# A change to a kernel

A Trainium2 kernel in raw Bass. Each change is traced through the code before it is run; then its result is given, and at the end why.

## The inputs

From the reference program:

~~~python
kernel_name = 'mk_flamingo_gated_d1_seqx_r2_ac3e38'
~~~

The reference program's inputs, by name, type and shape:

~~~text
x: float32 [2, 2048, 512]
ctx_768: float32 [2, 77, 384]
mask_BxS2_bf1: bool [2, 77]
g_xattn: float32 [1]
g_ffn: float32 [1]
L0_xattn_Wq: float32 [512, 512]
L0_xattn_Wk: float32 [384, 512]
L0_xattn_Wv: float32 [384, 512]
L0_xattn_Wo: float32 [512, 512]
L0_ffn_clip_x: float32 [1]
L0_ffn_clip_down: float32 [1]
L0_ffn_w_gate: float32 [1408, 512]
L0_ffn_w_up: float32 [1408, 512]
L0_ffn_w_down: float32 [512, 1408]
~~~

## The kernel

This version passes the check below. Parts that the changes do not touch are left out, as marked.

~~~python
from contextlib import ExitStack
import concourse.bass as bass
from concourse import mybir
F32 = mybir.dt.float32
F32R = mybir.dt.float32r
BF16 = mybir.dt.bfloat16
I8 = mybir.dt.int8
I32 = mybir.dt.int32
U8 = mybir.dt.uint8
ACT = mybir.ActivationFunctionType
ALU = mybir.AluOpType
X = mybir.AxisListType.X
RMAX = bass.bass_isa.ReduceOp.max
P = 128
B = 2
S = 2048
D = 512
KD = D // P
C = 384
KC = C // P
M = 77
H = 16
HD = D // H
HG = P // HD
NT = B * S // P
I = 1408
KI = I // P
HH = H // 2
HW = HH * M
GW = HG * M
KB = -(-HW // P)
VW = HD + 1
G = 512
TG = G // P
WC = -(-I // D)
NG = B * S // G
NS = 4
EPS = 1e-5
QMAX = 127.0
SCALE = HD ** -0.5
def heads_of(k):
    return P * k // M, (min(P * k + P, HW) - 1) // M
SLOT0 = [sum(heads_of(j)[1] - heads_of(j)[0] + 1 for j in range(k)) for k in range(KB + 1)]
ROWS = [min(P, HW - P * k) for k in range(KB)]
CHUNKS = [(0, 4), (4, 8), (8, 2 * KB)]
def flamingo_block(nc, x, ctx_in, mask, g_xattn, g_ffn, Wq, Wk, Wv, Wo, clip_x, clip_down,
# ... lines 47 to 49 left out
    h_spill = nc.dram_tensor("h_spill", [NS * TG, P, KI * P], F32, kind="Internal").ap()
    top = ExitStack()
    with top:
        def tensors(stack):
            def sb(name, shape, dt=F32):
                return stack.enter_context(nc.sbuf_tensor("sb_" + name, shape, dt))
            def pb(name, shape, dt=F32):
                return stack.enter_context(nc.psum_tensor("ps_" + name, shape, dt))
            def sem(name):
                return stack.enter_context(nc.semaphore(name))
            return sb, pb, sem
        sb, _, sem = tensors(top)
# ... lines 62 to 72 left out
        minus = sb("minus", [P, 1])
        step = sb("step", [P, 1])
        gates = sb("gates", [P, 4])
        tg = sb("tg", [P, 2])
        sig = sb("sig", [P, 2])
        attn = ExitStack()
        with attn:
            sb, _, sem = tensors(attn)
            wq_hi = sb("wq_hi", [P, KD, D], F32R)
            wq_lo = sb("wq_lo", [P, KD, D], F32R)
            xT_hi = [sb(f"xT_hi{i}", [P, KD, 2 * P], F32R) for i in range(2)]
            xT_lo = [sb(f"xT_lo{i}", [P, KD, 2 * P], F32R) for i in range(2)]
            q_hi = [sb("q_hi0", [P, KD, 2 * P], F32R)]
            q_lo = [sb("q_lo0", [P, KD, 2 * P], F32R)]
            q_hi.append(sb("q_hi1", [P, KD, 2 * P], F32R))
            q_lo.append(sb("q_lo1", [P, KD, 2 * P], F32R))
            wo_hi = sb("wo_hi", [P, KD, D], F32R)
            wo_lo = sb("wo_lo", [P, KD, D], F32R)
            k_hi = sb("k_hi", [P, B, KD, GW], F32R)
            k_lo = sb("k_lo", [P, B, KD, GW], F32R)
            vblk = sb("vblk", [P, B, 2, SLOT0[KB], VW])
            work = ExitStack()
            with work:
                sb, pb, sem = tensors(work)
                sg_e = sb("sg_e", [P, 2])
                sg_1 = sb("sg_1", [P, 2])
                xn = sb("xn", [P, D])
                prob = [sb(f"prob{i}", [P, 2, HW]) for i in range(2)]
                pT = sb("pT", [P, 2 * KB, P])
                o_sb = sb("o_sb", [P, D])
                oT_hi = sb("oT_hi", [P, KD, P], F32R)
                oT_lo = sb("oT_lo", [P, KD, P], F32R)
# ... lines 105 to 129 left out
                LATE = NT - 2 * (KC + KD)
# ... lines 131 to 165 left out
                g_zero = sem("g_zero")
# ... lines 167 to 176 left out
                v_klo = sem("v_klo")
# ... lines 178 to 180 left out
                a_khi = sem("a_khi")
# ... lines 182 to 195 left out
                v_qlo = sem("v_qlo")
# ... lines 197 to 209 left out
                a_qhi = sem("a_qhi")
# ... lines 211 to 223 left out
                NW = 2 * KI
                def span(n, size=1):
                    return bass.ds(n, size)
                def runs(n, last):
                    return not isinstance(n, int) or 0 <= n < last
                def wait(eng, sem_, value):
                    if not isinstance(value, int) or value > 0:
                        eng.wait_ge(sem_, value)
                def last_tile(m):
                    return isinstance(m, int) and m == NT - 1
                def oT(m):
                    if last_tile(m):
                        return xT_hi[0][:, :, 0:P], xT_lo[0][:, :, 0:P]
                    return oT_hi[:, :, :], oT_lo[:, :, :]
                def y_bank(m):
                    if last_tile(m):
                        return p_q[:, :, :].rearrange("p i n -> p (i n)")
                    return p_y[:, :]
                def row(n):
                    return x1[:, span(n), :].rearrange("p a d -> p (a d)")
                def tile_slots(eng, slot):
                    for n in range(4):
                        slot(n, n)
                    with eng.Fori(1, 5) as i:
                        for t in range(4):
                            slot(i * 4 + t, t)
                    for n in range(20, NT + 4):
                        slot(n, n % 4)
                block = work.enter_context(nc.Block("attention"))
                @block.sync
                def _(sp):
                    def weights(k):
                        return k.rearrange("(k p) n -> p k n", p=P)
                    def rows(w):
                        if w:
                            sp.wait_ge(v_wi8, w)
                        src = (w_gate if w < KI else w_up)[w % KI * P:(w % KI + 1) * P, :]
                        sp.dma_start(w_in[:, :], src).then_inc(d_w, 16)
# ... lines 262 to 269 left out
                    sp.wait_ge(v_v, 2 * B)
                    sp.wait_ge(g_zero, 9)
                    for k in range(KB):
                        head0, head1 = heads_of(k)
# ... lines 274 to 283 left out
                def _(pool):
                    def deviation(n, t):
                        mv, rs, nb = mv1[t % 2], rs1[t % 2], nb1[t % 2]
                        wait(pool, v_st, n + 1)
                        wait(pool, g_nb, n)
                        wait(pool, a_xn, n - 1)
                        pool.tensor_tensor(ve[:, :], mv[:, 1:2], eps[:, :], ALU.add).then_inc(g_self, 1)
                        pool.tensor_tensor(nmean[:, :], mv[:, 0:1], minus[:, :], ALU.mult).then_inc(g_self, 1)
                        wait(pool, g_self, 3 * n + 2)
                        pool.tensor_tensor(rs[:, :], ve[:, :], mhalf[:, :], ALU.pow).then_inc(g_self, 1)
                        wait(pool, g_self, 3 * n + 3)
                        pool.tensor_tensor(nb[:, :], nmean[:, :], rs[:, :], ALU.mult).then_inc(g_nb, 1)
                    def deviation2(m):
                        wait(pool, v_st2, m + 1)
                        wait(pool, g_nb2, m)
                        pool.tensor_tensor(ve2[:, :], mvt[:, 1:2], eps[:, :], ALU.add).then_inc(g_self2, 1)
                        pool.tensor_tensor(nmean2[:, :], mvt[:, 0:1], minus[:, :], ALU.mult).then_inc(g_self2, 1)
                        wait(pool, g_self2, 3 * m + 2)
                        pool.tensor_tensor(rs2[:, span(m)], ve2[:, :], mhalf[:, :], ALU.pow).then_inc(g_self2, 1)
                        wait(pool, g_self2, 3 * m + 3)
                        pool.tensor_tensor(nb2[:, span(m)], nmean2[:, :], rs2[:, span(m)], ALU.mult)\
                            .then_inc(g_nb2, 1)
                    def slot(n, t):
                        if runs(n + 5, NT):
                            deviation(n + 5, t + 5)
                        if runs(n - 3, NT):
                            deviation2(n - 3)
                        if runs(n, NW):
                            wait(pool, v_wam, n + 1)
                            wait(pool, v_wi8, n + 1)
                            wait(pool, t_wT, n)
                            pool.tensor_tensor(swgu[:, span(n)], w_am[:, :], step[:, :], ALU.mult).then_inc(g_sc, 1)
                            pool.tensor_copy(w_bf[:, :], w_i8[:, :]).then_inc(g_wbf, 1)
                    pool.memset(identf[:, :], 0.0).then_inc(g_zero, 1)
                    pool.wait_ge(g_zero, 1)
                    pool.affine_select(out=identf[:, :], in_=identf[:, :], compare_op=ALU.not_equal, fill=1.0,
                                       base=0, pattern=[[-1, P]], channel_multiplier=1).then_inc(g_id, 1)
                    pool.iota(ramp_i[:, :, :], [[0, B], [-1, M]], M, 0).then_inc(g_zero, 1)
                    pool.memset(mhalf[:, :], -0.5).then_inc(g_zero, 1)
                    pool.memset(eps[:, :], EPS).then_inc(g_zero, 1)
                    pool.memset(minus[:, :], -1.0).then_inc(g_zero, 1)
                    pool.memset(step[:, :], 1.0 / QMAX).then_inc(g_zero, 1)
                    pool.memset(k_hi[:, :, :, :].bitcast(F32), 0.0).then_inc(g_zero, 1)
                    pool.memset(k_lo[:, :, :, :].bitcast(F32), 0.0).then_inc(g_zero, 1)
                    pool.memset(vblk[:, :, :, :, :], 0.0).then_inc(g_zero, 1)
                    pool.wait_ge(g_zero, 9)
                    for n in range(5):
                        deviation(n, n)
                    tile_slots(pool, slot)
                @block.scalar
                def _(act):
                    def normalise(n, t):
                        wait(act, g_nb, n + 1)
                        wait(act, t_x, n)
                        act.activation(xn[:, :], x1[:, span(n), :].rearrange("p a d -> p (a d)"), ACT.Identity,
                                       bias=nb1[t % 2][:, :], scale=rs1[t % 2][:, :]).then_inc(a_xn, 1)
                    def x_part(n, t):
                        wait(act, t_x, n + 1)
                        wait(act, t_q, n - t % 2 - 2)
                        act.copy(xT_hi[t // 2][:, :, t % 2 * P:(t % 2 + 1) * P], p_x[:, :, :]).then_inc(a_xhi, 1)
                    def q_part(m, t):
                        wait(act, t_q, m + 1)
                        wait(act, t_s, 2 * (m - t % 2) - 4)
                        act.copy(q_hi[t // 2][:, t % 2 * 2:t % 2 * 2 + 2, :], p_q[:, :, :]).then_inc(a_qhi, 1)
                    def slot(n, t):
                        if runs(n - 2, NT):
                            wait(act, t_oT, n - 1)
                            if not last_tile(n - 2):
                                wait(act, t_y, n - 2)
                            act.copy(oT(n - 2)[0], p_x[:, :, :]).then_inc(a_ohi, 1)
                        if isinstance(n, int) and n == 1:
                            act.wait_ge(l_v, 16 * SLOT0[KB])
                        for c, (k0, k1) in enumerate(CHUNKS):
                            if c == 2 and runs(n - 4, NT):
                                wait(act, g_nb2, n - 3)
                                wait(act, v_xmax, n - 4)
                                act.activation(xabs[:, :], row(n - 4), ACT.Abs, bias=nb2[:, span(n - 4)],
                                               scale=rs2[:, span(n - 4)]).then_inc(a_abs, 1)
                            if runs(n - 1, NT):
                                wait(act, t_p, 3 * (n - 1) + c + 1)
                                wait(act, t_o, 2 * (n - 1) - (c == 0))
                                act.copy(pT[:, k0:k1, :], p_p[c % 2][:, 0:k1 - k0, :]).then_inc(a_p, 1)
                        if runs(n - 1, NW):
                            wait(act, t_wT, n)
                            w = n - 1
                            act.copy(wgu[:, span(w // KI), :, span(w % KI * P, P)]
                                     .rearrange("p a k i -> p (a k) i"),
                                     p_x[:, :, 0:P // 2].bitcast(BF16)).then_inc(a_wT, 1)
                        for half in range(2):
                            if runs(n, NT):
                                wait(act, v_sub, 2 * n + half + 1)
                                act.activation(prob[t % 2][:, half, :], prob[t % 2][:, half, :], ACT.Exp,
                                               scale=SCALE).then_inc(a_exp, 1)
                            if half == 0 and runs(n + 2, NT):
                                q_part(n + 2, (t + 2) % 4)
                        if runs(n + 4, NT):
                            x_part(n + 4, t)
                        if runs(n + 5, NT):
                            normalise(n + 5, t + 5)
                        if isinstance(n, int) and n == 1:
                            act.wait_ge(l_wo, 16)
                            act.copy(wo_hi[:, :, :], wo_raw).then_inc(a_wo, 1)
                            act.wait_ge(t_v, B)
                            act.wait_ge(v_wq, 1)
                            act.dma_start(x1[:, 12:NT - KD, :], x_v[:, 12:NT - KD, :]).then_inc(l_x[4], 16)
                        if isinstance(n, int) and n == 2:
                            act.wait_ge(v_wo, 1)
                            act.dma_start(x1[:, NT - KD:NT, :], x_v[:, NT - KD:NT, :]).then_inc(l_x[5], 16)
                    def bcast(a):
                        return a.rearrange("(a n) -> a n", a=1).broadcast_to([P, 1])
                    act.dma_start(mask_u[:, :, :], mask.rearrange("(a b) m -> a b m", a=1)
                                  .broadcast_to([P, B, M])).then_inc(l_mask, 16)
# ... lines 396 to 400 left out
                    normalise(0, 0)
                    x_part(0, 0)
                    normalise(1, 1)
                    act.wait_ge(l_wq, 16)
                    act.copy(wq_hi[:, :, :], wq_raw).then_inc(a_wq, 1)
                    x_part(1, 1)
                    normalise(2, 2)
                    act.wait_ge(l_small, 64)
                    act.activation(tg[:, :], gates[:, 0:2], ACT.Tanh).then_inc(a_tg, 1)
                    act.activation(sg_e[:, :], gates[:, 2:4], ACT.Exp, scale=-1.0).then_inc(a_tg, 1)
                    act.wait_ge(t_k, 2)
                    act.wait_ge(g_zero, 7)
                    for j in range(HG):
                        for i in range(2):
                            act.copy(k_hi[HD * j:HD * j + HD, :, 2 * i:2 * i + 2, M * j:M * j + M],
                                     p_k[HD * j:HD * j + HD, i, :, 0:B * M]
                                     .rearrange("p g (b m) -> p b g m", b=B)).then_inc(a_khi, 1)
                    q_part(0, 0)
                    x_part(2, 2)
                    normalise(3, 3)
                    q_part(1, 1)
                    x_part(3, 3)
                    normalise(4, 4)
                    tile_slots(act, slot)
                @block.vector
                def _(dve):
                    def stats(n):
                        dve.bn_stats(bn1[:, :], x1[:, span(n), :].rearrange("p a d -> p (a d)")).then_inc(v_bn, 1)
                    def stats_end(n, t):
                        dve.bn_aggr(mv1[t % 2][:, :], bn1[:, :]).then_inc(v_st, 1)
                    def stats_both(n):
                        wait(dve, v_st, n)
                        stats(n)
                        wait(dve, v_bn, n + 1)
                        wait(dve, g_nb, n - 1)
                        stats_end(n, n)
                    def x_part(n, t):
                        wait(dve, a_xhi, n + 1)
                        wait(dve, t_q, n - t % 2 - 2)
                        cols = slice(t % 2 * P, (t % 2 + 1) * P)
                        dve.tensor_tensor(xT_lo[t // 2][:, :, cols], p_x[:, :, :],
                                          xT_hi[t // 2][:, :, cols].bitcast(F32), ALU.subtract).then_inc(v_xlo, 1)
                    def q_part(m, t):
                        wait(dve, a_qhi, m + 1)
                        wait(dve, t_s, 2 * (m - t % 2) - 4)
                        chunks = slice(t % 2 * 2, t % 2 * 2 + 2)
                        dve.tensor_tensor(q_lo[t // 2][:, chunks, :], p_q[:, :, :],
                                          q_hi[t // 2][:, chunks, :].bitcast(F32), ALU.subtract).then_inc(v_qlo, 1)
                    def half_scores():
                        return p_s[:, :, 0:GW].rearrange("p g (h m) -> p g h m", h=HG)
                    def scores_max(n, half):
                        wait(dve, t_s, 2 * n + half + 1)
                        wait(dve, v_sub, 2 * n + half)
                        dve.tensor_reduce(smax[:, half, :].rearrange("p (g h) -> p g h", g=2), half_scores(), X,
                                          ALU.max).then_inc(v_max, 1)
                    def scores_sub(n, t, half):
                        wait(dve, v_max, 2 * n + half + 1)
                        wait(dve, t_p, 3 * (n - 1))
                        dve.tensor_tensor(
                            prob[t % 2][:, half, :].rearrange("p (g h m) -> p g h m", g=2, h=HG), half_scores(),
                            smax[:, half, :].rearrange("p (g h) -> p g h", g=2).unsqueeze(3)
                            .broadcast_to([P, 2, HG, M]), ALU.subtract).then_inc(v_sub, 1)
                    def outputs_rec(n, half):
                        wait(dve, t_o, 2 * n + half + 1)
                        wait(dve, v_o, 2 * n + half)
                        dve.reciprocal(rden[:, half, :], p_o[:, :, HD]).then_inc(v_rec, 1)
                    def outputs_norm(n, half):
                        wait(dve, v_rec, 2 * n + half + 1)
                        wait(dve, t_oT, n)
                        dve.tensor_tensor(o_sb[:, half * HH * HD:(half + 1) * HH * HD]
                                          .rearrange("p (h d) -> p h d", h=HH), p_o[:, :, 0:HD],
                                          rden[:, half, :].unsqueeze(2).broadcast_to([P, HH, HD]), ALU.mult)\
                           .then_inc(v_o, 1)
                    def out_part(m):
                        wait(dve, a_ohi, m + 1)
                        if not last_tile(m):
                            wait(dve, t_y, m)
                        o_hi, o_lo = oT(m)
                        dve.tensor_tensor(o_lo, p_x[:, :, :], o_hi.bitcast(F32), ALU.subtract).then_inc(v_olo, 1)
                    def slot(n, t):
                        if isinstance(n, int) and n == NT + 1:
# ... lines 482 to 523 left out
                        if isinstance(n, int) and n == 2:
                            dve.wait_ge(a_wo, 1)
                            dve.tensor_tensor(wo_lo[:, :, :], wo_raw, wo_hi[:, :, :].bitcast(F32),
                                              ALU.subtract).then_inc(v_wo, 1)
                        if runs(n - 4, NT):
                            wait(dve, a_abs, n - 3)
                            dve.tensor_reduce(xmax[:, span(n - 4)], xabs[:, :], X, ALU.max).then_inc(v_xmax, 1)
                        if runs(n + 2, NT):
                            q_part(n + 2, (t + 2) % 4)
# ... lines 533 to 553 left out
                    def self_done(k):
                        dve.wait_ge(v_mask, k)
                    dve.wait_ge(g_id, 1)
                    dve.tensor_copy(identb[:, :], identf[:, :]).then_inc(idb, 1)
                    dve.wait_ge(l_mask, 16 * (1 + B))
                    dve.wait_ge(g_zero, 2)
                    dve.tensor_copy(keep[:, :, :], mask_u[:, :, :]).then_inc(v_mask, 1)
                    dve.tensor_copy(ramp[:, :, :], ramp_i[:, :, :]).then_inc(v_mask, 1)
# ... lines 562 to 571 left out
                    self_done(8)
                    dve.tensor_tensor(first[:, :, :], first[:, :, :], keep[:, :, :], ALU.mult).then_inc(v_mask, 1)
                    dve.tensor_tensor(keepT[:, :], keepT[:, :], none[0:M, :], ALU.add).then_inc(v_mask, 1)
                    dve.wait_ge(l_x[0], 16)
                    for n in range(2):
                        stats_both(n)
                    def by_chunk(a):
                        return a[:, :, :].unsqueeze(1).broadcast_to([P, KC, B, M])
# ... lines 580 to 582 left out
                    self_done(10)
                    dve.tensor_tensor(pick, cT, by_chunk(first), ALU.mult).then_inc(v_mask, 1)
                    dve.tensor_tensor(cK, cT, by_chunk(keep), ALU.mult).then_inc(v_mask, 1)
                    self_done(11)
# ... lines 587 to 590 left out
                    self_done(14)
                    dve.tensor_tensor(cK, cK, pick, ALU.add).then_inc(v_ck, 1)
                    x_part(0, 0)
                    dve.wait_ge(a_wq, 1)
                    dve.tensor_tensor(wq_lo[:, :, :], wq_raw, wq_hi[:, :, :].bitcast(F32),
                                      ALU.subtract).then_inc(v_wq, 1)
                    x_part(1, 1)
                    dve.wait_ge(l_x[1], 16)
                    stats_both(2)
                    dve.wait_ge(g_zero, 8)
                    for j in range(HG):
                        for i in range(2):
                            rows, cols = slice(HD * j, HD * j + HD), slice(M * j, M * j + M)
                            dve.wait_ge(a_khi, 2 * j + i + 1)
                            dve.tensor_tensor(k_lo[rows, :, 2 * i:2 * i + 2, cols],
                                              p_k[rows, i, :, 0:B * M].rearrange("p g (b m) -> p b g m", b=B),
                                              k_hi[rows, :, 2 * i:2 * i + 2, cols].bitcast(F32),
                                              ALU.subtract).then_inc(v_klo, 1)
                    dve.wait_ge(a_tg, 2)
                    for b in range(B):
                        dve.wait_ge(t_v, b + 1)
                        dve.tensor_scalar(v_sb[:, b, :, 0:HD], p_v[b][0:M, :].rearrange("p (h d) -> p h d", h=H),
                                          tg[0:M, 0:1], keepT[:, b:b + 1], ALU.mult, ALU.mult).then_inc(v_v, 1)
                        dve.tensor_copy(v_sb[:, b, :, HD], keepT[:, b:b + 1].broadcast_to([M, H])).then_inc(v_v, 1)
                    dve.wait_ge(v_v, 2 * B)
                    dve.memset(p_p[1][:, 0, :], 0.0).then_inc(v_zero, 1)
                    q_part(0, 0)
                    stats_both(3)
                    x_part(2, 2)
# ... lines 620 to 629 left out
                def _(pe):
                    def three(o, hi, lo, rhi, rlo, first, last):
                        pe.matmul(o, hi, rhi, start=first, stop=False)
                        pe.matmul(o, hi, rlo, start=False, stop=False)
                        return pe.matmul(o, lo, rhi, start=False, stop=last)
                    def x_transpose(n):
                        wait(pe, a_xn, n + 1)
                        wait(pe, v_xlo, n)
                        for k in range(KD):
                            last = pe.transpose(p_x[:, k, :], xn[:, k * P:(k + 1) * P], identf[:, :])
                        last.then_inc(t_x, 1)
                    def queries(m, t, part):
                        if part == 0:
                            wait(pe, v_xlo, m - t % 2 + 2)
                            wait(pe, v_qlo, m)
                        g = t % 2 * 2 + part
                        cols = slice(g * P, (g + 1) * P)
                        xh, xl = xT_hi[t // 2], xT_lo[t // 2]
                        for k in range(KD):
                            last = three(p_q[:, part, :], wq_hi[:, k, cols], wq_lo[:, k, cols],
                                         xh[:, k, :], xl[:, k, :], k == 0, k == KD - 1)
                        if part:
                            last.then_inc(t_q, 1)
                    def scores(n, t, half):
                        wait(pe, v_qlo, n - t % 2 + 2)
                        wait(pe, v_sub, 2 * n + half)
                        b = n // (S // P)
                        rows = slice(t % 2 * P, (t % 2 + 1) * P)
                        for i in range(2):
                            g = 2 * half + i
                            qh, ql = q_hi[t // 2][:, g, rows], q_lo[t // 2][:, g, rows]
                            def keys(a):
                                return a[:, span(b), g, :].rearrange("p a n -> p (a n)")
                            s = p_s[:, i, 0:GW]
                            pe.matmul(s, qh, keys(k_hi), start=True, stop=False)
                            pe.matmul(s, qh, keys(k_lo), start=False, stop=False)
                            last = pe.matmul(s, ql, keys(k_hi), start=False, stop=True)
                        last.then_inc(t_s, 1)
                    def prob_transpose(n, t, c):
                        wait(pe, a_exp, 2 * n + (1 if c == 0 else 2))
                        wait(pe, a_p, 3 * n + (0, -1, 1)[c])
                        if isinstance(n, int) and n == 0:
                            pe.wait_ge(v_zero, 1)
                        k0, k1 = CHUNKS[c]
                        for k in range(k0, k1):
                            half, j = divmod(k, KB)
                            last = pe.transpose(p_p[c % 2][0:ROWS[j], k - k0, :],
                                                prob[t % 2][:, half, P * j:P * j + ROWS[j]], identf[:, :])
                        last.then_inc(t_p, 1)
                    def outputs(n, half):
# ... lines 680 to 682 left out
                        for j in range(KB):
                            first, end = heads_of(j)
                            rows = slice(0, ROWS[j])
                            last = pe.matmul(
                                p_o[:, first:end + 1, :].rearrange("p h d -> p (h d)"),
                                pT[rows, half * KB + j, :],
                                vblk[rows, span(b), half, SLOT0[j]:SLOT0[j + 1], :]
# ... lines 690 to 692 left out
                    def keep_warm(times):
                        for _ in range(times):
                            last = pe.matmul(p_q[:, 0, 0:P], identf[:, :], identf[:, :], start=True, stop=True)
                        last.then_inc(t_warm, 1)
                    def out_transpose(m):
                        wait(pe, v_o, 2 * m + 2)
                        if isinstance(m, int):
                            wait(pe, v_xlo, min(m + 6, NT))
                            wait(pe, v_olo, m)
                        else:
                            wait(pe, v_xlo, m + 6)
                        for k in range(KD):
                            last = pe.transpose(p_x[:, k, :], o_sb[:, k * P:(k + 1) * P], identf[:, :])
                        last.then_inc(t_oT, 1)
                    def project(m):
                        wait(pe, v_olo, m + 1)
                        if not last_tile(m):
                            wait(pe, v_x1, m)
                        if isinstance(m, int) and m == 0:
                            pe.wait_ge(v_wo, 1)
                        (o_hi, o_lo), bank = oT(m), y_bank(m)
                        for k in range(KD):
                            last = three(bank, o_hi[:, k, :], o_lo[:, k, :],
                                         wo_hi[:, k, :], wo_lo[:, k, :], k == 0, k == KD - 1)
                        last.then_inc(t_y, 1)
                    def slot(n, t):
                        if runs(n, NT):
                            scores(n, t, 0)
                        if runs(n - 2, NT - 1):
                            out_transpose(n - 2)
                        if runs(n - 1, NT):
                            prob_transpose(n - 1, (t - 1) % 4, 0)
                            prob_transpose(n - 1, (t - 1) % 4, 1)
                        if runs(n + 2, NT):
                            queries(n + 2, (t + 2) % 4, 0)
                        ending = isinstance(n, int) and NT - 2 <= n <= NT
                        if ending:
                            keep_warm(4)
                        if runs(n - 1, NT):
                            outputs(n - 1, 0)
                        if runs(n, NT):
                            scores(n, t, 1)
                        if runs(n - 1, NT):
                            prob_transpose(n - 1, (t - 1) % 4, 2)
                        if runs(n - 1, NW):
                            wait(pe, g_wbf, n)
                            if isinstance(n, int) and n == 1:
                                pe.wait_ge(idb, 1)
                            wait(pe, v_olo, n - 1)
                            wait(pe, v_xlo, n + 4)
                            for k in range(KD):
                                last = pe.transpose(p_x[:, k, 0:P // 2].bitcast(BF16), w_bf[:, k * P:(k + 1) * P],
                                                    identb[:, :])
                            last.then_inc(t_wT, 1)
                        if runs(n + 2, NT):
                            queries(n + 2, (t + 2) % 4, 1)
                        if ending:
                            keep_warm(3)
                        if runs(n - 1, NT):
                            outputs(n - 1, 1)
                        if runs(n + 4, NT):
                            wait(pe, v_olo, n - 1)
                            wait(pe, a_wT, n if not isinstance(n, int) else min(n, NW))
                            x_transpose(n + 4)
                        if isinstance(n, int) and n == NT:
                            keep_warm(4)
                            out_transpose(n - 1)
                        if runs(n - 2, NT):
                            project(n - 2)
# ... lines 762 to 773 left out
                    for g in range(KD):
                        for k in range(KC):
                            last = pe.matmul(p_k[:, g // 2, g % 2, 0:B * M], wk_raw[:, k, g * P:(g + 1) * P],
                                             cK[:, k, :, :].rearrange("p b m -> p (b m)"),
                                             start=(k == 0), stop=(k == KC - 1))
                        if g % 2:
                            last.then_inc(t_k, 1)
                    pe.wait_ge(l_wv, 16)
                    for b in range(B):
                        for k in range(KC):
                            last = pe.matmul(p_v[b][0:M, :], cT[:, k, b, :], wv_raw[:, k, :],
                                             start=(k == 0), stop=(k == KC - 1))
                        last.then_inc(t_v, 1)
                    pe.wait_ge(v_wq, 1)
                    for m in range(2):
                        queries(m, m, 0)
                        queries(m, m, 1)
                        x_transpose(m + 2)
                    pe.wait_ge(v_klo, 2 * HG)
                    tile_slots(pe, slot)
        ffn = ExitStack()
        with ffn:
            sb, _, sem = tensors(ffn)
            wdT = sb("wdT", [P, KI, D], BF16)
            h = sb("h", [P, NS * TG, KI, P])
            hmax = sb("hmax", [P, NG * KI])
            h_out = [sem(f"h_out{i}") for i in range(NS)]
            up = ExitStack()
            with up:
                sb, pb, sem = tensors(up)
                xqT = [sb(f"xqT{i}", [P, KD, G], BF16) for i in range(2)]
                xq8 = [sb(f"xq8{i}", [P, D], I8) for i in range(2)]
# ... lines 806 to 845 left out
                def wd_cols(q):
                    return slice(q * D, min(q * D + D, I))
                def wd_step(u):
                    r, k = divmod(u, WC + 2)
                    return (r, k) if isinstance(u, int) and 0 <= r < KD else (None, None)
                def wd_chunk(u):
                    r, k = wd_step(u)
                    return r * WC + k - 2 if r is not None and k >= 2 else None
                def groups(eng, group):
                    for g in range(2):
                        group(g, g, g)
                    with eng.Fori(1, NG // 2 - 1) as i:
                        for j in range(2):
                            group(i * 2 + j, j, i % 2 * 2 + j)
                    for g in range(NG - 2, NG):
                        group(g, g % 2, g % NS)
                def more(g):
                    return not isinstance(g, int) or g + 1 < NG
                block = up.enter_context(nc.Block("up"))
                @block.sync
                def _(sp):
                    for r in range(KD):
                        sp.dma_start(wd_raw[:, r, :], w_down[r * P:(r + 1) * P, :]).then_inc(l_wd[r], 16)
                    for g in range(NG - NS):
                        sp.wait_ge(v_h, KI * (g + 1))
                        sp.dma_start(h_spill[g * TG:(g + 1) * TG].rearrange("t p n -> p t n"),
                                     h[:, g * TG:(g + 1) * TG, :, :].rearrange("p t k n -> p t (k n)"))\
                          .then_inc(h_out[g], 16)
                    for g in range(NG - NS):
                        sp.wait_ge(h_out[g], 16)
                @block.gpsimd
                def _(pool):
                    pool.wait_ge(v_am, 1)
                    pool.partition_all_reduce(amax[:, :], am1[:, :], P, RMAX).then_inc(g_am, 1)
                    for n in range(TG, NT):
                        pool.wait_ge(a_xq8, n + 1)
                        pool.wait_ge(t_t, n - 1)
                        pool.tensor_copy(xqb[n % 2][:, :], xq8[n % 2][:, :]).then_inc(c_xqb, 1)
                @block.scalar
                def _(act):
                    def quantise(n, t):
                        wait(act, c_xqb, n - 1)
                        act.activation(xq8[t % 2][:, :], x1[:, span(n), :].rearrange("p a d -> p (a d)"), ACT.Identity,
                                       bias=nbq[:, span(n)], scale=rsq[:, span(n)]).then_inc(a_xq8, 1)
                    def place(n, j, t):
                        wait(act, t_t, n + 1)
                        act.copy(xqT[j][:, :, t * P:(t + 1) * P], p_t[t % 2][:, 0:KD, :]).then_inc(c_xqT, 1)
                    def down_part(u):
                        c = wd_chunk(u - 1)
                        if c is not None:
                            n = wd_cols(c % WC).stop - wd_cols(c % WC).start
                            act.wait_ge(v_wd8, c + 1)
                            if c >= 2:
                                act.wait_ge(t_wd, c - 1)
                            act.copy(wd_bf[c % 2][:, 0:n], wd_i8[c % 2][:, 0:n]).then_inc(a_wdb, 1)
                        c = wd_chunk(u - 3)
                        if c is not None:
# ... lines 903 to 931 left out
                def _(dve):
# ... lines 933 to 943 left out
                    def down_part(u):
# ... lines 945 to 947 left out
                        if k < 2:
                            dve.wait_ge(l_wd[r], 16)
                            for q in ((0, 1), (2,))[k]:
                                dve.tensor_reduce(wd_am[:, r, q:q + 1], wd_raw[:, r, wd_cols(q)], X, ALU.max,
                                                  apply_absolute_value=True).then_inc(v_wd, 1)
                        steps = (WC + 3) * r + WC
                        if k == 1:
# ... lines 955 to 967 left out
                    def group(g, j, slot):
# ... lines 969 to 972 left out
                        for i in range(KI):
# ... lines 974 to 981 left out
                            dve.tensor_reduce(hmax[:, span(u)], block_, mybir.AxisListType.XY, ALU.max,
                                              apply_absolute_value=True).then_inc(v_hmax, 1)
                            if isinstance(g, int) and g < 2:
                                down_part(u)
                    def place(n):
                        dve.wait_ge(t_t, n + 1)
                        dve.tensor_copy(xqT[0][:, :, n * P:(n + 1) * P], p_t[n % 2][:, 0:KD, :]).then_inc(c_xqT, 1)
# ... lines 989 to 999 left out
                    def tile_transpose(n, t):
                        wait(pe, c_xqb, n + 1)
                        wait(pe, c_xqT, n - 1)
                        for k in range(KD):
                            last = pe.transpose(p_t[t % 2][:, k, :], xqb[t % 2][:, k * P:(k + 1) * P], identb[:, :])
                        last.then_inc(t_t, 1)
# ... lines 1006 to 1034 left out
            with down:
# ... lines 1036 to 1042 left out
                NY = 4
# ... lines 1044 to 1064 left out
                RT = NS * TG
                block = down.enter_context(nc.Block("down"))
                @block.sync
                def _(sp):
                    with sp.Fori(0, 2) as r:
                        for k in range(RT):
                            v = r * RT + k
                            sp.wait_ge(g_out, v + 1)
                            sp.dma_start(out_v[:, span((v + RT) % NT), :].rearrange("p a d -> p (a d)"),
                                         yd[k % NY]).then_inc(o_out[k % NY], 16)
                    for i in range(NY):
                        sp.wait_ge(o_out[i], 16 * (2 * RT // NY))
                @block.gpsimd
                def _(pool):
                    pool.memset(ones[:, :], 1.0).then_inc(g_one, 1)
                    pool.wait_ge(v_hm, 1)
                    pool.partition_all_reduce(hmx[:, :], hm1[:, :], P, RMAX).then_inc(g_hm, 1)
                    with pool.Fori(0, 2) as r:
                        for k in range(RT):
                            v = r * RT + k
                            pool.wait_ge(v_yd, v + KD + 1)
                            pool.tensor_tensor(yd[k % NY], yd[k % NY],
                                               x1[:, span((v + RT) % NT), :].rearrange("p a d -> p (a d)"),
                                               ALU.add).then_inc(g_out, 1)
                @block.scalar
                def _(act):
                    for v in range(2 * RT):
                        act.wait_ge(v_h8, v + 1)
                        if v >= 4:
                            act.wait_ge(t_z, v - 3)
                        act.copy(hq[v % 4][:, :, :], h8[v % 2][:, :, :]).then_inc(a_hq, 1)
                        if v < RT:
                            act.dma_start(h[:, v, :, :].rearrange("p k n -> p (k n)"), h_spill[v])\
                               .then_inc(h_in[v], 16)
# ... lines 1099 to 1110 left out
                    def quantise(v, k):
                        wait(dve, a_hq, v - 1)
                        dve.tensor_scalar(h8[k % 2][:, :, :], h[:, k, :, :], shi[:, :], None,
                                          ALU.mult).then_inc(v_h8, 1)
                    def scale_out(v, k):
                        wait(dve, t_z, v + 1)
                        wait(dve, o_out[k % NY], 16 * (v // NY))
                        dve.tensor_tensor(yd[k % NY], p_z[k % 4][:, :], dscale[:, :], ALU.mult)\
                           .then_inc(v_yd, 1)
# ... lines 1120 to 1134 left out
                    def keep_warm(times):
                        for _ in range(times):
                            last = pe.matmul(p_z[3][:, :], wdT[:, 0, 0:P], wdT[:, 0, :], start=True, stop=True)
                        last.then_inc(t_warm, 1)
# ... lines 1139 to 1154 left out
_INS = ['x', 'ctx_768', 'mask_BxS2_bf1', 'g_xattn', 'g_ffn', 'L0_xattn_Wq', 'L0_xattn_Wk', 'L0_xattn_Wv',
        'L0_xattn_Wo', 'L0_ffn_clip_x', 'L0_ffn_clip_down', 'L0_ffn_w_gate', 'L0_ffn_w_up', 'L0_ffn_w_down']
def kernel(**inputs):
# ... lines 1158 to 1163 left out
    for name in _INS:
        a = _np.ascontiguousarray(inputs[name])
        arrays[f"in_{name}_dram"] = a
        args.append(nc.dram_tensor(f"in_{name}_dram", a.shape, _mybir.dt.from_np(a.dtype),
                                   kind="ExternalInput").ap())
    shape = inputs['x'].shape
    args.append(nc.dram_tensor("out_0_dram", shape, _mybir.dt.float32, kind="ExternalOutput").ap())
# ... lines 1171 to 1174 left out
~~~

## The check

Each version is built for the chip and then run in the instruction-level simulator with its race detector on. The run must end, and the outputs must be finite and agree with the reference within bounds. A version can fail by a data race, a semaphore race, a deadlock, NaN or inf, wrong values, a read of memory that it has not written, or a refusal by the build. The simulator fills memory that was never written with NaN and refuses most reads of bytes that still belong to an earlier tile.

## Change 1, to the kernel above

~~~diff
--- before.py
+++ after.py
@@ -82,14 +82,11 @@
             wq_lo = sb("wq_lo", [P, KD, D], F32R)
             xT_hi = [sb(f"xT_hi{i}", [P, KD, 2 * P], F32R) for i in range(2)]
             xT_lo = [sb(f"xT_lo{i}", [P, KD, 2 * P], F32R) for i in range(2)]
-            q_hi = [sb("q_hi0", [P, KD, 2 * P], F32R)]
-            q_lo = [sb("q_lo0", [P, KD, 2 * P], F32R)]
-            q_hi.append(sb("q_hi1", [P, KD, 2 * P], F32R))
-            q_lo.append(sb("q_lo1", [P, KD, 2 * P], F32R))
+            q_parts = [sb(f"q_parts{i}", [P, KD, 2, 2 * P], F32R) for i in range(2)]
             wo_hi = sb("wo_hi", [P, KD, D], F32R)
             wo_lo = sb("wo_lo", [P, KD, D], F32R)
-            k_hi = sb("k_hi", [P, B, KD, GW], F32R)
-            k_lo = sb("k_lo", [P, B, KD, GW], F32R)
+            k_both = sb("k_both", [P, B, KD, 2, 2 * M], F32R)
+            k_low = sb("k_low", [P, B, KD, 2, 2 * M], F32R)
             vblk = sb("vblk", [P, B, 2, SLOT0[KB], VW])
             work = ExitStack()
             with work:
@@ -323,8 +320,8 @@
                     pool.memset(eps[:, :], EPS).then_inc(g_zero, 1)
                     pool.memset(minus[:, :], -1.0).then_inc(g_zero, 1)
                     pool.memset(step[:, :], 1.0 / QMAX).then_inc(g_zero, 1)
-                    pool.memset(k_hi[:, :, :, :].bitcast(F32), 0.0).then_inc(g_zero, 1)
-                    pool.memset(k_lo[:, :, :, :].bitcast(F32), 0.0).then_inc(g_zero, 1)
+                    pool.memset(k_both[:, :, :, :, :].bitcast(F32), 0.0).then_inc(g_zero, 1)
+                    pool.memset(k_low[:, :, :, :, :].bitcast(F32), 0.0).then_inc(g_zero, 1)
                     pool.memset(vblk[:, :, :, :, :], 0.0).then_inc(g_zero, 1)
                     pool.wait_ge(g_zero, 9)
                     for n in range(5):
@@ -344,7 +341,10 @@
                     def q_part(m, t):
                         wait(act, t_q, m + 1)
                         wait(act, t_s, 2 * (m - t % 2) - 4)
-                        act.copy(q_hi[t // 2][:, t % 2 * 2:t % 2 * 2 + 2, :], p_q[:, :, :]).then_inc(a_qhi, 1)
+                        for pair in range(2):
+                            rows = slice(64 * pair, 64 * pair + 64)
+                            act.copy(q_parts[t // 2][rows, t % 2 * 2:t % 2 * 2 + 2, pair, :], p_q[rows, :, :])\
+                               .then_inc(a_qhi, 1)
                     def slot(n, t):
                         if runs(n - 2, NT):
                             wait(act, t_oT, n - 1)
@@ -410,11 +410,13 @@
                     act.activation(sg_e[:, :], gates[:, 2:4], ACT.Exp, scale=-1.0).then_inc(a_tg, 1)
                     act.wait_ge(t_k, 2)
                     act.wait_ge(g_zero, 7)
-                    for j in range(HG):
-                        for i in range(2):
-                            act.copy(k_hi[HD * j:HD * j + HD, :, 2 * i:2 * i + 2, M * j:M * j + M],
-                                     p_k[HD * j:HD * j + HD, i, :, 0:B * M]
-                                     .rearrange("p g (b m) -> p b g m", b=B)).then_inc(a_khi, 1)
+                    for shift in (0, 64):
+                        for j in range(HG):
+                            rows, to = [slice(r, r + HD) for r in (HD * j, (HD * j + shift) % P)]
+                            for i in range(2):
+                                act.copy(k_both[to, :, 2 * i:2 * i + 2, j // 2, M * (j % 2):M * (j % 2) + M],
+                                         p_k[rows, i, :, 0:B * M].rearrange("p g (b m) -> p b g m", b=B))\
+                                   .then_inc(a_khi, 1)
                     q_part(0, 0)
                     x_part(2, 2)
                     normalise(3, 3)
@@ -441,11 +443,14 @@
                         dve.tensor_tensor(xT_lo[t // 2][:, :, cols], p_x[:, :, :],
                                           xT_hi[t // 2][:, :, cols].bitcast(F32), ALU.subtract).then_inc(v_xlo, 1)
                     def q_part(m, t):
-                        wait(dve, a_qhi, m + 1)
+                        wait(dve, a_qhi, 2 * m + 2)
                         wait(dve, t_s, 2 * (m - t % 2) - 4)
                         chunks = slice(t % 2 * 2, t % 2 * 2 + 2)
-                        dve.tensor_tensor(q_lo[t // 2][:, chunks, :], p_q[:, :, :],
-                                          q_hi[t // 2][:, chunks, :].bitcast(F32), ALU.subtract).then_inc(v_qlo, 1)
+                        for pair in range(2):
+                            rows, other = [slice(64 * p, 64 * p + 64) for p in (pair, 1 - pair)]
+                            dve.tensor_tensor(q_parts[t // 2][other, chunks, pair, :], p_q[rows, :, :],
+                                              q_parts[t // 2][rows, chunks, pair, :].bitcast(F32),
+                                              ALU.subtract).then_inc(v_qlo, 1)
                     def half_scores():
                         return p_s[:, :, 0:GW].rearrange("p g (h m) -> p g h m", h=HG)
                     def scores_max(n, half):
@@ -600,11 +605,12 @@
                     dve.wait_ge(g_zero, 8)
                     for j in range(HG):
                         for i in range(2):
-                            rows, cols = slice(HD * j, HD * j + HD), slice(M * j, M * j + M)
+                            rows, chunks = slice(HD * j, HD * j + HD), slice(2 * i, 2 * i + 2)
+                            cols = slice(M * (j % 2), M * (j % 2) + M)
                             dve.wait_ge(a_khi, 2 * j + i + 1)
-                            dve.tensor_tensor(k_lo[rows, :, 2 * i:2 * i + 2, cols],
+                            dve.tensor_tensor(k_low[rows, :, chunks, j // 2, cols],
                                               p_k[rows, i, :, 0:B * M].rearrange("p g (b m) -> p b g m", b=B),
-                                              k_hi[rows, :, 2 * i:2 * i + 2, cols].bitcast(F32),
+                                              k_both[rows, :, chunks, j // 2, cols].bitcast(F32),
                                               ALU.subtract).then_inc(v_klo, 1)
                     dve.wait_ge(a_tg, 2)
                     for b in range(B):
@@ -641,7 +647,7 @@
                     def queries(m, t, part):
                         if part == 0:
                             wait(pe, v_xlo, m - t % 2 + 2)
-                            wait(pe, v_qlo, m)
+                            wait(pe, v_qlo, 2 * m)
                         g = t % 2 * 2 + part
                         cols = slice(g * P, (g + 1) * P)
                         xh, xl = xT_hi[t // 2], xT_lo[t // 2]
@@ -651,19 +657,18 @@
                         if part:
                             last.then_inc(t_q, 1)
                     def scores(n, t, half):
-                        wait(pe, v_qlo, n - t % 2 + 2)
+                        wait(pe, v_qlo, 2 * (n - t % 2) + 4)
                         wait(pe, v_sub, 2 * n + half)
                         b = n // (S // P)
                         rows = slice(t % 2 * P, (t % 2 + 1) * P)
                         for i in range(2):
                             g = 2 * half + i
-                            qh, ql = q_hi[t // 2][:, g, rows], q_lo[t // 2][:, g, rows]
-                            def keys(a):
-                                return a[:, span(b), g, :].rearrange("p a n -> p (a n)")
-                            s = p_s[:, i, 0:GW]
-                            pe.matmul(s, qh, keys(k_hi), start=True, stop=False)
-                            pe.matmul(s, qh, keys(k_lo), start=False, stop=False)
-                            last = pe.matmul(s, ql, keys(k_hi), start=False, stop=True)
+                            for pair in range(2):
+                                q = q_parts[t // 2][:, g, pair, rows]
+                                o = p_s[:, i, 2 * M * pair:2 * M * (pair + 1)]
+                                for keys, first in ((k_both, True), (k_low, False)):
+                                    last = pe.matmul(o, q, keys[:, span(b), g, pair, :]
+                                                     .rearrange("p a n -> p (a n)"), start=first, stop=not first)
                         last.then_inc(t_s, 1)
                     def prob_transpose(n, t, c):
                         wait(pe, a_exp, 2 * n + (1 if c == 0 else 2))
@@ -790,6 +795,7 @@
                         queries(m, m, 1)
                         x_transpose(m + 2)
                     pe.wait_ge(v_klo, 2 * HG)
+                    pe.wait_ge(a_khi, 4 * HG)
                     tile_slots(pe, slot)
         ffn = ExitStack()
         with ffn:
~~~

### Trace

1. The diff, hunk by hunk.
- Allocation: q_hi/q_lo become `q_parts` [128,4,2,256]; k_hi/k_lo [128,2,4,308] become `k_both`, `k_low` [128,2,4,2,154].
- Pool: the two memsets move to k_both and k_low; g_zero counts 7 and 8.
- ACT `q_part`: two copies of 64 partitions out of p_q, so a_qhi gains 2 per call.
- ACT key copies: 16 instead of 8, the second eight shifted by 64 partitions; a_khi ends at 16.
- DVE `q_part`: a_qhi target 2m+2, two subtracts with output on the other half; v_qlo gains 2 per call.
- DVE key residual: new indices into k_low and k_both.
- PE `queries` and `scores`: v_qlo targets doubled; four matmuls per p_s bank.
- PE prologue: added `pe.wait_ge(a_khi, 4 * HG)`.

2. Space. q per buffer: before 2×4×256×4 = 8192 B, now 4×2×256×4 = 8192 B. Keys: 2×4×308×4 = 9856 B, now 2×4×2×154×4 = 9856 B each. The SBUF total is unchanged and no PSUM tensor is added.

3. Is the arithmetic the same? HD=32, HG=4. For pair 0, ACT writes q hi of features 0–63 on partitions 0–63; DVE writes `p_q[rows] - hi` to `other` = 64–127. k_both pair 0 (j=0,1): shift 0 puts head 0 on partitions 0–31, columns 0–76, and head 1 on 32–63, columns 77–153; shift 64 repeats them on 64–95 and 96–127. So q·k_both = qh·kh + ql·kh. k_low pair 0 holds lo on 0–63 and zeros on 64–127, giving qh·kl. For pair 1, hi sits on 64–127 and lo on 0–63. j=2 goes to 64–95 and (64+64)%128 = 0–31; j=3 goes to 96–127 and 32–63. k_low pair 1 is on 64–127, meeting hi. The three terms of the old code are all present. Output columns 154·pair + 77·(j%2) = 77·j, which is the layout `half_scores` reads.

4. Is every byte written before it is read? Tile m with t even writes chunks 0:2, t odd chunks 2:4, each on both pairs and all 128 partitions (ACT one half, DVE the other). The off-block parts of k_both and k_low come from the memsets. ACT keeps `wait_ge(g_zero, 7)` and DVE `wait_ge(g_zero, 8)`, and the memsets are still the seventh and eighth increments, all from one engine. Nothing unwritten reaches a matmul.

5. Counts. ACT q_part(m) leaves a_qhi at 2m+2: m=0 gives 2, m=31 gives 64; DVE waits for exactly these. `queries(m)` part 0 needs q_part(m−1) done, which is v_qlo = 2m: m=1 needs 2, m=31 needs 62. `scores` n=0,1 needs 4 (m=0,1 done), n=16,17 needs 36, n=30,31 needs 64, the final value. Each target is the old one doubled, so no new cycle arises among these. Lines 482–523, 533–553, 620–629, 680–682 and 690–692 are left out and are not judged.

6. Reuse of q_parts. Both writers keep `wait t_s, 2*(m - t%2) - 4`. For m=4 the target is 4, meaning scores of tiles 0 and 1 finished with buffer 0; t_s still rises once per `scores` call, on the last matmul. The DVE writes of one call go to [64:128, pair 0] and [0:64, pair 1] and read [0:64, pair 0] and [64:128, pair 1]: disjoint, so the two consecutive subtracts share no bytes. ACT leaves p_q before DVE starts, by a_qhi ≥ 2m+2.

7. Accumulation in p_s. Bank i gets start on columns 0–153, accumulate, then start on 154–307, accumulate. The Trainium skill, "PSUM — Partial Sum Buffer", states that a first matmul clears bits and not data, and that matmuls complete in program order. Pair 0's group has ended when pair 1's start clears the bank's bits, so its sums survive.

8. Operand legality. The cross-partition moves are 0→64, 32→96, 64→0, 96→32 for 32 partitions on ACT, and 64-partition halves on DVE; all start on quadrant edges. Each DVE subtract has one PSUM input and one SBUF input on the same start partition. Matmul operands span 128 partitions, with moving width 154 and output offset 616 B. Whether a float32r matmul has further width limits, the Trainium skill does not say; 154 is even. No printed line shows a refusal, and a small doubt stays.

9. k_both ordering. DVE step (j,i) waits a_khi ≥ 2j+i+1, which is the shift-0 copy of the same block. The shift-64 copies write the opposite partition half of each pair, which DVE never reads. PE reads them only after a_khi ≥ 16, and k_low after v_klo ≥ 8. SBUF is ordered here.

10. Do ACT and DVE meet in a p_k bank? `p_k[:, i, g%2, 0:154]`: each i lies within a bank or is one. ACT's copies 9–16 read p_k quadrants 0,0,1,1,2,2,3,3 again. DVE's subtracts wait only for a_khi 1..8, so subtract (j=0,i=0) on quadrant 0 can run with copy 9 on the same partitions and columns, and no semaphore separates them. The same skill page states that two engines reading one bank and quadrant collide, reads included. In the old order, subtract (0,0) overlapped only copy (0,1) or copies on later quadrants, which is clear if each i has its own bank; the shape of p_k is left out. The new overlap therefore has no counterpart that the printed old code certainly had. DVE's progress: it reaches the loop after `stats_both(2)`, which needs l_x[1] and g_nb ≥ 1, so it may trail ACT or lag into copies 9–16. If it trails closely, (3,1) runs beside copy 9 on another quadrant; if it starts late, same-quadrant overlap is open.

11. Who overwrites p_k's banks after ACT's late reads? Previously the last p_k reader was DVE. After t_k, PE writes p_v and, in `queries(0)`, p_q. ACT's q_part(0) follows its key copies, and `queries(1)` waits v_qlo ≥ 2, hence a_qhi ≥ 2, which lies behind copy 16 on ACT's in-order queue. `dve.memset(p_p[1][:, 0, :], 0.0)` comes after DVE's key loop with no a_khi ≥ 16 wait; whether p_k aliases p_p[1] is in lines left out. Slot writes are covered by the added a_khi ≥ 16.

12. Weighing. Values, counts, space and SBUF order all close. The open item is step 10: ACT copies 9–16 and DVE subtracts 1–8 read the same p_k bank and quadrant with nothing ordering them. It is a read against a read, so no byte has an unordered writer, but the check counts a PSUM bank conflict as a data race, and the absence of an ordering line holds on every schedule. A build refusal over shifted partitions or width 154 would come earlier yet has no printed support. The forecast is a bank conflict on p_k, with a pass as the close second should the reads not be flagged.

Verdict before the run: it fails with a data race (chance of passing: 42 in 100).

### Result

The version failed with a data race.

~~~text
PsumBankConflict: PSUM bank conflict (core 0): DVE READ(ps_s) and the earlier Activation READ(ps_s) both use PSUM bank 0, partitions 0-31, and nothing orders them: the earlier instruction is Activation instruction #24 and engine DVE is only synchronized with Activation instructions through #16.
Prior Instruction I-673 : ACT TensorCopy out=[dt.float32r@sb_k_both_set+157696:[[2464, 32], [1232, 2], [308, 2], [1, 77]]] in=[dt.float32@ps_s_set:[[1024, 32], [77, 2], [256, 2], [1, 77]]]  update:S[a_khi]++1
Current Instruction I-1552 : DVE TensorTensor wait:S[a_khi]>=1 out=[dt.float32r@sb_k_low_set:[[2464, 32], [1232, 2], [308, 2], [1, 77]]] in=[dt.float32@ps_s_set:[[1024, 32], [77, 2], [256, 2], [1, 77]], dt.float32@sb_k_both_set:[[2464, 32], [1232, 2], [308, 2], [1, 77]]] op=AluOpType.subtract  update:S[v_klo]++1
~~~

## Trying a fix

Step 10 found it. The prior instruction writes `k_both` from offset 157696 = 64 × 2464, partition 64: copy 9. The current one is subtract (0,0), whose `a_khi>=1` covers Activation #16, not #24. Waiting for `4 * HG` = 16 also orders the other seven pairs.

~~~diff
--- before.py
+++ after.py
@@ -608,5 +608,5 @@
                             rows, chunks = slice(HD * j, HD * j + HD), slice(2 * i, 2 * i + 2)
                             cols = slice(M * (j % 2), M * (j % 2) + M)
-                            dve.wait_ge(a_khi, 2 * j + i + 1)
+                            dve.wait_ge(a_khi, 4 * HG)
                             dve.tensor_tensor(k_low[rows, :, chunks, j // 2, cols],
                                               p_k[rows, i, :, 0:B * M].rearrange("p g (b m) -> p b g m", b=B),
~~~

All 16 key copies now finish before the first subtract, so ACT and DVE no longer share a p_k bank there. ACT reaches those copies without anything from DVE's later lines, since `normalise(2, 2)` needs only `stats_both(2)`, so no cycle arises. Allocation and increments stay the same. The doubled `a_qhi` and `v_qlo` counts agree at every printed wait. What remains is a left-out line that still waits on an old count, or a fault later in the run. Chance of passing: 87 in 100.

The patched version passed the check.

The run confirms that ordering the key copies before the subtracts clears the conflict, and that no fault lay behind it; the patched version was not run on a chip. The fault is cured with more order than needed: `2 * HG + 2 * j + i + 1` would cover each block, so the overlap with later copies is given up. The forecast's "needs only `stats_both(2)`" is false: `wait(act, t_x, n)` also rests on DVE's earlier `x_part(0, 0)`. That line too comes before the key loop, so the conclusion that no cycle arises stands.

## Why change 1 failed

The Trainium skill, "PSUM — Partial Sum Buffer", gives the rule: two engines on one bank and quadrant collide, read against read included. Before the change, each ACT copy after the awaited one went to a later quadrant or to the other `i`, likely the other bank.

A chip would be harmed whenever the two reads overlap in time: that page reports status 1004 and wrong data for colliding readers.

The trace in hindsight. Step 10 decided it and holds. Its reading of the old order rested on the left-out shape of `p_k`; the message shows it inside `ps_s`, with rows of 1024 fp32, which fits one bank per `i`.

Step 11's doubt about `p_p[1]` also rests on left-out lines. In the patched version the memset follows a wait for all 16 key copies, so the passing run does not test that doubt.

Step 8's doubt is settled for the build: shifted partitions and width 154 were accepted. Step 12's doubt whether read against read is flagged is settled by the message.

To carry over. When a change adds an engine's read or write of a PSUM bank, list every other engine's reads and writes of the same bank and quadrant and check that each is ordered before or after the new access. Here the per-block waits counted only the first pass of copies and left the second pass unordered.
